# A change to a kernel

A Trainium2 kernel in raw Bass. Each change is traced through the code before it is run; then its result is given, and at the end why.

## The inputs

From the reference program:

~~~python
kernel_name = 'mk_gnn_ffn_d1_gnn_r8_351ed9'
~~~

The reference program's inputs, by name, type and shape:

~~~text
x: float32 [6250, 256]
src: int32 [206250]
dst: int32 [206250]
L0_gnn_W: float32 [4, 256, 64]
L0_gnn_a_src: float32 [4, 64]
L0_gnn_a_dst: float32 [4, 64]
L0_ffn_gate_w: float32 [256, 16]
L0_ffn_gate_b: float32 [16]
L0_ffn_w1: float32 [16, 256, 512]
L0_ffn_b1: float32 [16, 512]
L0_ffn_w2: float32 [16, 512, 256]
L0_ffn_b2: float32 [16, 256]
L0_ffn_gamma: float32 [256]
L0_ffn_beta: float32 [256]
~~~

## The kernel

This version passes the check below. Parts that the changes do not touch are left out, as marked.

~~~python
from contextlib import ExitStack
import concourse.bass as bass
from concourse import mybir
F32 = mybir.dt.float32
I32 = mybir.dt.int32
BF16 = mybir.dt.bfloat16
ALU = mybir.AluOpType
ACT = mybir.ActivationFunctionType
AX = mybir.AxisListType
P = 128
G = 4
RING = 8
# ... lines 13 to 20 left out
BATCH = 3
TINY = 1e-30
RMAX = bass.bass_isa.ReduceOp.max
# ... lines 24 to 29 stand in the diff
    counted = rounds is None
    if counted:
        rounds = (count - head - tail) // unroll
    def peeled(i):
        for stage, lag in stages:
            if 0 <= i - lag and (not counted or i - lag < count):
                stage(i - lag, (i - lag) % unroll, (i - lag) // unroll)
    for i in range(head):
        peeled(i)
    with eng.Fori(0, rounds) as r:
        for u in range(unroll):
            for stage, lag in stages:
                at = head + u - lag
                stage(r * unroll + at, at % unroll, r + at // unroll)
    if counted:
        for i in range(head + rounds * unroll, count + last):
            peeled(i)
        return
    for i in range(last):
        for stage, lag in stages:
# ... lines 50 to 55 stand in the diff
    N, D = out.shape
    HEADS, DH = a_src.shape
    EXPERTS, _, F = w1.shape
    TOP = 2
    NT = -(-N // P)
    REST = N - (NT - 1) * P
    KD = D // P
    FC = F // P
    ROW = D + HEADS
# ... lines 65 to 70 stand in the diff
    FULL_CHUNKS = E // P
    KEPT = NT - 1 - 32
    DR, HEAD = 4, 12
    MOST = (N * TOP + EXPERTS * (P - 1)) // P
    TILES = HEAD + -(-(MOST - HEAD) // DR) * DR
    assert N * TOP // P > HEAD
# ... lines 77 to 81 left out
    def sem(name):
        return nc.alloc_semaphore(name=name)
# ... lines 84 to 89 left out
    with whole:
# ... lines 91 to 102 left out
        iota_f = sb(attention, "iota_f", [P, 512])
# ... lines 104 to 112 left out
        visit_base = sb(graph, "visit_base", [P, VISITS])
        visit_tile = sb(graph, "visit_tile", [1, VISITS], I32)
        visit_group = sb(graph, "visit_group", [1, VISITS], I32)
        visit_word = sb(graph, "visit_word", [1, VISITS], I32)
# ... lines 117 to 119 left out
        BULK = 6
        def bulk_rstd(step, stats, at, ready):
# ... lines 122 to 127 left out
            nc.vector.scalar_tensor_tensor(out=a, in0=b, scalar=1.0 / D, in1=a, op0=ALU.mult, op1=ALU.add).then_inc(ready, 1)
        def stepper(eng, semaphore, base=0):
            count = [0]
            def step(instruction):
                count[0] += 1
                instruction.then_inc(semaphore, 1)
                eng.wait_ge(semaphore, base + count[0])
            return step
        apart = sem("apart")
# ... lines 137 to 139 left out
        PART = (NT - 1) // XC
# ... lines 141 to 155 left out
        with ExitStack() as ctx:
# ... lines 157 to 183 left out
            def _(sp):
# ... lines 185 to 227 left out
            def _(act):
# ... lines 229 to 236 left out
                def root(part, at):
                    act.wait_ge(a_var, part + 1)
                    nc.scalar.activation(rstd[:, at], ln_tmp[:, 0, at], ACT.Sqrt, bias=eps_col[:, 0:1]).then_inc(a_root, 1)
# ... lines 240 to 256 left out
            def _(pool):
# ... lines 258 to 260 left out
                nc.gpsimd.iota(iota_i[:, :], [[1, 512]], base=0, channel_multiplier=0).then_inc(a_const, 1)
                nc.gpsimd.iota(iota_pi[:, :], [[1, 1]], base=0, channel_multiplier=1).then_inc(a_const, 1)
                pool.wait_ge(a_identz, 1)
                nc.gpsimd.affine_select(out=ident[:, :], in_=ident[:, :], compare_op=ALU.not_equal, fill=1.0,
                                        base=0, pattern=[[-1, P]], channel_multiplier=1).then_inc(a_const, 1)
                def arrive(part):
                    pool.wait_ge(a_x[part], 16)
                    pool.sem_inc(a_arrived, 1)
                def arrive_turned(pieces):
                    for i in pieces:
                        pool.wait_ge(a_xT[i], 16)
                        pool.sem_inc(a_turned, 1)
# ... lines 273 to 289 left out
            def _(dve):
# ... lines 291 to 296 left out
                for k in range(2):
                    nc.vector.tensor_tensor(wprod[:, k, :, :], wcat[:, :, 0:D], over(rows_bc[:, k * D:(k + 1) * D].unsqueeze(1), [P, KD, D]),
                                            ALU.mult).then_inc(a_wprod, 1)
# ... lines 300 to 303 left out
                def centre(c):
                    dve.wait_ge(a_sums, 1)
                    nc.vector.scalar_tensor_tensor(out=centred[:, c, :], in0=psW[:, 0:D + 2 * HEADS], scalar=-1.0 / D, in1=wcat[:, c, :],
                                                   op0=ALU.mult, op1=ALU.add).then_inc(a_centred, 1)
# ... lines 308 to 325 left out
                def next_part(t, s, r):
# ... lines 327 to 347 left out
                def find_spread(i, lo, hi):
# ... lines 349 to 351 left out
                    nc.vector.tensor_scalar(spread[:, i, HEADS:SH], spread[:, i, SH:SH + HEADS], -1.0, None, ALU.mult).then_inc(a_spread, 1)
                def aside(t, s, r):
# ... lines 354 to 362 left out
                    if t == TABLES + 3:
# ... lines 364 to 367 left out
                        nc.vector.tensor_scalar(below[:, 0, 0:VISITS], iota_f[:, 0:VISITS], thr[:, 2:3], None, ALU.is_ge).then_inc(a_ge, 1)
                        nc.vector.tensor_scalar(below[:, 1, 0:GROUPS], iota_f[:, 0:GROUPS], thr[:, 1:2], None, ALU.is_gt).then_inc(a_ge, 1)
                    if t == TABLES + 6:
                        dve.wait_ge(a_cnt, 2)
                        step(nc.vector.tensor_scalar(visit_base[:, :], psA[1][:, 0:VISITS], -float(P), None, ALU.mult))
                        step(nc.vector.tensor_copy(visit_tile[:, :], psA[1][0:1, 0:VISITS]))
                        step(nc.vector.scalar_tensor_tensor(out=visit_group[:, :], in0=psA[1][0:1, 0:VISITS], scalar=-1.0,
                                                            in1=iota_f[0:1, 0:VISITS], op0=ALU.mult, op1=ALU.add))
                        step(nc.vector.tensor_scalar(visit_slot[:, :], visit_group[:, :], RING - 1, None, ALU.bitwise_and))
# ... lines 377 to 382 stand in the diff
                    if t == EARLY + 5:
                        dve.wait_ge(a_edges[0], 16)
                        step(nc.vector.tensor_scalar(dst_mod[:, :], dst_raw[:, :], P - 1, None, ALU.bitwise_and))
                        nc.vector.tensor_copy(dst_mod_h[:, :], dst_mod[:, :]).then_inc(a_mod, 1)
                pipeline(dve, NT, PART, PART, [(next_part, 0), (aside, 0), (copy_es, 3)], tail=PART + 1)
# ... lines 388 to 393 left out
                step(nc.vector.tensor_scalar(npass_f[:, 1:2], npass_f[:, 0:1], 1.0 / LEVEL, 1.0, ALU.mult, ALU.add))
                nc.vector.tensor_scalar(npass_i[:, :], npass_f[:, 1:2], float(PASSES_MAX), None, ALU.min).then_inc(a_passes, 1)
# ... lines 396 to 399 left out
            def _(pe):
# ... lines 401 to 405 left out
                def aside(t, s, r):
# ... lines 407 to 411 left out
                    if t == TABLES + 4:
                        pe.wait_ge(a_ge, 2)
                        nc.tensor.matmul(psA[1][:, 0:VISITS], ones[0:NT, :], below[0:NT, 0, 0:VISITS], start=True, stop=True).then_inc(a_cnt, 1)
                        nc.tensor.matmul(psA[2][:, 0:GROUPS], ones[0:NT, :], below[0:NT, 1, 0:GROUPS], start=True, stop=True).then_inc(a_cnt, 1)
# ... lines 416 to 430 left out
        nc.all_engine_barrier()
        b_vstep = sem("b_vstep")
        b_pstep = sem("b_pstep"); b_nodes = sem("b_nodes")
# ... lines 434 to 440 stand in the diff
        b_fstep = sem("b_fstep"); b_rden = sem("b_rden"); b_scaled = sem("b_scaled"); b_added = sem("b_added")
        b_stats = sem("b_stats"); b_var = sem("b_var")
        SETTLED = 3 * PART
# ... lines 444 to 449 stand in the diff
            decided = sb(ctx, "decided", [P, NT, HEADS])
            pass_tmp = sb(ctx, "pass_tmp", [P, NT, HEADS])
            passes_left = sb(ctx, "passes_left", [P, 32])
            rden_b = pass_tmp
            stats_b = decided[:, :, :].rearrange("p t h -> p (t h)")[:, 0:PART * 6].rearrange("p (t c) -> p t c", c=6)
            ring = sb(ctx, "ring", [P, RING, G, ROW])
            es_edge = sb(ctx, "es_edge", [P, 4, G, HEADS])
            S = xs[:, KEPT:KEPT + 2 * SR, :].rearrange("p (s o) c -> p s (o c)", o=2).rearrange("p s (g e) -> p s g e", g=G)
            ST = xs[:, KEPT + 2 * SR:KEPT + 4 * SR, :].rearrange("p (s o) c -> p s (o c)", o=2)
            dst_bc = sb(ctx, "dst_bc", [P, RING, G * P], BF16)
            earg = sb(ctx, "earg", [P, 4, 3, G * HEADS])
            msg = sb(ctx, "msg", [P, SR, G, ROW])
            psE = [ps(ctx, f"psEb{i}") for i in range(SR // 2)]
            psM = [ps(ctx, f"psMb{i}") for i in range(2)]
            psP = [ps(ctx, f"psPb{i}") for i in range(2)]
            def dest_of(s):
                return psE[s // 2][:, (s % 2) * G * SH:(s % 2 + 1) * G * SH]
            block = ctx.enter_context(nc.Block())
            @block.sync
            def _(sp):
                npass = sp.value_load(npass_i[0:1, 0:1], min_val=1, max_val=PASSES_MAX)
                with sp.Fori(0, npass) as k:
# ... lines 472 to 516 stand in the diff
                            nc.gpsimd.indirect_dma_start(ring[:, s, c, :], None, z_table,
# ... lines 518 to 538 stand in the diff
                                                      over(level[:, :].unsqueeze(1), [P, NT, HEADS]), ALU.add))
                    pass_step(nc.vector.scalar_tensor_tensor(out=pass_tmp[:, :, :], in0=pass_tmp[:, :, :], scalar=SLOPE,
                                                             in1=pass_tmp[:, :, :], op0=ALU.mult, op1=ALU.max))
                    pass_step(nc.vector.scalar_tensor_tensor(out=nodes[:, :, HEADS:SH], in0=decided[:, :, :], scalar=FAR,
                                                             in1=pass_tmp[:, :, :], op0=ALU.mult, op1=ALU.add))
# ... lines 544 to 546 left out
                    pass_step(nc.vector.tensor_scalar(passes_left[:, 2:3], passes_left[:, 1:2], -1.0, 1.0, ALU.mult, ALU.add))
                    for h in range(HEADS):
                        nc.vector.tensor_tensor(acc[:, :, h * DH:(h + 1) * DH], acc[:, :, h * DH:(h + 1) * DH],
# ... lines 550 to 601 stand in the diff
                            nc.vector.tensor_scalar(at, at, passes_left[:, 1:2], passes_left[:, 2:3], ALU.mult, ALU.add).then_inc(b_rden, 1)
# ... lines 603 to 669 stand in the diff
                    def weight(v, s, r):
                        n = v - CLOSED - 1 if isinstance(v, int) else -1
# ... lines 672 to 711 stand in the diff
        c_root = sem("c_root"); c_gate = sem("c_gate"); c_xn = sem("c_xn"); c_xT_ps = sem("c_xT_ps")
        c_xT = sem("c_xT"); c_log_ps = sem("c_log_ps"); c_log = sem("c_log"); c_gap = sem("c_gap")
        c_exp = sem("c_exp"); c_strict = sem("c_strict"); c_taken = sem("c_taken"); c_rank = sem("c_rank")
        c_b1 = sem("c_b1"); c_b1_ps = sem("c_b1_ps"); c_iota = sem("c_iota");
        c_valid = sem("c_valid"); c_saved = [sem(f"c_saved{i}") for i in range(4)]
        c_slot = sem("c_slot"); c_low = sem("c_low"); c_eq = sem("c_eq"); c_by_tile = sem("c_by_tile")
        c_x = [sem(f"c_x{i}") for i in range(3)]
        c_past = sem("c_past"); c_past_ps = sem("c_past_ps")
        c_by_part = sem("c_by_part"); c_listed = sem("c_listed")
        with ExitStack() as ctx:
# ... lines 722 to 734 left out
            total = sb(ctx, "total", [P, EXPERTS, NT])
            upto = sb(ctx, "upto", [P, EXPERTS, NT])
            resets = sb(ctx, "resets", [P, EXPERTS, NT])
            reverse_i = sb(ctx, "reverse_i", [P, EXPERTS], I32)
            reverse = sb(ctx, "reverse", [P, EXPERTS])
# ... lines 740 to 745 left out
            iota_h = sb(ctx, "iota_h", [P, P], BF16)
            tile_h = sb(ctx, "tile_h", [P, NT], BF16)
# ... lines 748 to 763 left out
            def _(sp):
                for i, lo in enumerate((KEPT, 2 * PART, 3 * PART)):
                    hi = (i + 2) * PART
                    sp.dma_start(xs[:, lo:hi, :], x[:, lo:hi, :]).then_inc(c_x[i], 16)
# ... lines 768 to 777 left out
            def _(pool):
                nc.gpsimd.iota(reverse_i[:, :], [[-1, EXPERTS]], base=EXPERTS, channel_multiplier=0).then_inc(c_iota, 1)
                nc.gpsimd.memset(valid[:, :], 1.0).then_inc(c_valid, 1)
                pool.wait_ge(c_valid, 1)
                nc.gpsimd.affine_select(out=valid[:, NT - 1:NT], in_=valid[:, NT - 1:NT], compare_op=ALU.is_ge, fill=0.0,
                                        base=REST - 1, pattern=[[0, 1]], channel_multiplier=-1).then_inc(c_iota, 1)
                nc.gpsimd.affine_select(out=strict[:, :], in_=ones[:, :], compare_op=ALU.is_gt, fill=0.0,
                                        base=0, pattern=[[1, P]], channel_multiplier=-1).then_inc(c_strict, 1)
                for landed in c_x:
                    pool.wait_ge(landed, 16)
                    pool.sem_inc(c_arrived, 1)
                for n, (k, lo, hi) in enumerate(LISTS):
# ... lines 790 to 792 left out
                    nc.gpsimd.tensor_tensor(high[:, n % LR, 0:hi - lo, 0, :], high[:, n % LR, 0:hi - lo, 2, :],
                                            over(tile_h[:, lo:hi].unsqueeze(2), [P, hi - lo, TILES]), ALU.mult).then_inc(c_by_tile, 1)
            @block.scalar
            def _(act):
                def root(part, at):
                    if not (isinstance(part, int) and part == 0):
                        act.wait_ge(c_var, part)
                    nc.scalar.activation(rstd[:, at], ln_tmp[:, 0, at], ACT.Sqrt, bias=eps_col[:, 0:1]).then_inc(c_root, 1)
# ... lines 801 to 810 left out
                def weight(t, s, r):
# ... lines 812 to 830 left out
            def _(pe):
# ... lines 832 to 859 left out
                for n, (k, lo, hi) in enumerate(LISTS):
# ... lines 861 to 869 left out
                    rounds = (hi - lo - 2) // 4
# ... lines 871 to 877 left out
            def _(dve):
                step = stepper(dve, c_vstep)
                late = slice(SETTLED, NT)
# ... lines 881 to 883 left out
                def tile_stats(t):
                    nc.vector.bn_stats(stats[:, bass.ds(t, 1), :].rearrange("p o s -> p (o s)"),
                                       xs[:, bass.ds(t, 1), :].rearrange("p o c -> p (o c)")).then_inc(c_stats, 1)
# ... lines 887 to 899 stand in the diff
                    return n, slice(XC * PART, NT) if n == 1 else bass.ds((r + 1) * PART, PART)
                def add_sums(t, s, r):
                    static = isinstance(r, int)
                    if static and r >= XC or s % 2 or s >= 8:
                        return
                    n, _ = part_of(r)
                    if s == 0 and not (static and r == 0):
# ... lines 907 to 913 stand in the diff
                        return
                    at = bass.ds((r + 1) * PART + s // 2 * BATCH, BATCH)
                    nc.vector.tensor_tensor(xs[:, at, :], xs[:, at, :], acc[:, at, 0:D], ALU.add).then_inc(c_added, 1)
                def next_part(t, s, r):
                    static = isinstance(r, int)
# ... lines 919 to 921 left out
                    if s % 2 and s < 8 and (n == PART or s == 1):
                        dve.wait_ge(c_added, r * (PART // BATCH) + s // 2 + 1)
                        for u in range(s // 2 * BATCH, min(s // 2 * BATCH + BATCH, n)):
# ... lines 925 to 931 left out
                def norm(t, s, r):
                    if not early(t, 4):
                        dve.wait_ge(c_xT_ps, t - 3)
                        dve.wait_ge(c_saved[s % 4], 16 * (r * (PART // 4) + s // 4))
                    nc.vector.tensor_scalar(xn[:, s % 4, :], xs[:, bass.ds(t, 1), :].rearrange("p o c -> p (o c)"),
                                            mean[:, bass.ds(t, 1)], rstd[:, bass.ds(t, 1)],
                                            ALU.subtract, ALU.mult).then_inc(c_xn, 1)
                def keep_logit(t, s, r):
# ... lines 940 to 946 stand in the diff
                for k in range(TOP):
                    step(nc.vector.tensor_reduce(top[:, k, :], logits[:, :, :], AX.X, ALU.max))
                    step(nc.vector.tensor_tensor(work[:, :, :], logits[:, :, :], over(top[:, k, :].unsqueeze(2), wide), ALU.is_equal))
                    step(nc.vector.tensor_tensor(work[:, :, :], work[:, :, :], rev, ALU.mult))
                    step(nc.vector.tensor_reduce(best[:, :], work[:, :, :], AX.X, ALU.max))
                    step(nc.vector.tensor_tensor(hot[:, k, :, :], rev, over(best[:, :].unsqueeze(2), wide), ALU.is_equal))
                    if k < TOP - 1:
                        step(nc.vector.scalar_tensor_tensor(out=logits[:, :, :], in0=hot[:, k, :, :], scalar=-FAR,
                                                            in1=logits[:, :, :], op0=ALU.mult, op1=ALU.add))
                nc.vector.tensor_tensor(gap[:, 0, :], top[:, 1, :], top[:, 0, :], ALU.subtract).then_inc(c_gap, 1)
                step(nc.vector.tensor_tensor(taken[:, :, :], hot[:, 0, :, :], hot[:, 1, :, :], ALU.add))
                nc.vector.tensor_tensor(taken[:, :, :], taken[:, :, :], over(valid[:, :].unsqueeze(2), wide), ALU.mult).then_inc(c_taken, 1)
# ... lines 959 to 987 left out
                nc.vector.tensor_scalar(past[:, :], iota_f[0:EXPERTS, 0:TILES], own_end[:, 0:1], None, ALU.is_ge).then_inc(c_past, 1)
# ... lines 989 to 1036 left out
        with ExitStack() as ctx:
# ... lines 1038 to 1050 left out
            def _(sp):
# ... lines 1052 to 1060 left out
            def _(pool):
                def fetch(j, s, r):
# ... lines 1063 to 1065 left out
                    pool.sem_inc(apart, 1)
                    nc.gpsimd.indirect_dma_start(rows_sb[:, s, :], None, norm_rows,
                                                 bass.IndirectOffsetOnAxis(ap=src_sb[:, s, :], axis=0)).then_inc(d_rows[s], 16)
                def put(j, s, r):
                    pool.wait_ge(d_y, j + 1)
                    pool.wait_ge(d_dst, j + 1)
                    pool.sem_inc(apart, 1)
                    nc.gpsimd.indirect_dma_start(pair_rows, bass.IndirectOffsetOnAxis(ap=dst_sb[:, s, :], axis=0),
                                                 y_sb[:, s, :], None).then_inc(d_stored[s], 16)
                rounds = load_rounds(pool)
                pipeline(pool, None, DR, HEAD, [(fetch, 0), (put, DR + 2)], rounds=rounds)
                for s in range(DR):
                    pool.wait_ge(d_stored[s], rounds * 16 + 16 * (HEAD // DR))
                pool.sem_inc(d_done, 1)
            @block.tensor
            def _(pe):
# ... lines 1082 to 1109 left out
            def _(act):
# ... lines 1111 to 1120 left out
                def relu(j, s, r):
# ... lines 1122 to 1125 left out
                    for f in range(FC):
                        last = nc.scalar.activation(hid[:, s % 2, f, :], psH[s % 2][:, f * P:(f + 1) * P], ACT.Relu,
                                                    bias=b1T[:, bass.ds(e, 1), f:f + 1].rearrange("p o f -> p (o f)"))
# ... lines 1129 to 1131 left out
            def _(dve):
# ... lines 1133 to 1164 left out
        with ExitStack() as ctx:
# ... lines 1166 to 1171 left out
            def _(act):
                def root(t, s, r):
                    act.wait_ge(e_var, t + 1)
                    nc.scalar.activation(mv[:, s, 8:9], mv[:, s, 7:8], ACT.Sqrt, bias=eps_col[:, 0:1]).then_inc(e_root, 1)
# ... lines 1176 to 1185 left out
            def _(pe):
# ... lines 1187 to 1199 left out
            def _(dve):
# ... lines 1201 to 1203 left out
                def variance(t, s, r):
                    dve.wait_ge(e_sum, t + 1)
                    dve.sem_inc(apart, 1)
# ... lines 1207 to 1210 left out
                def scale(t, s, r):
                    if not early(t, ER):
                        dve.wait_ge(e_out[s], 16 * r)
                    nc.vector.scalar_tensor_tensor(out=y[:, s, :], in0=psS[s % DG][:, 0:D], scalar=mv[:, s, 6:7], in1=affine[:, 0:D],
                                                   op0=ALU.subtract, op1=ALU.mult).then_inc(e_fin, 1)
# ... lines 1216 to 1218 left out
            def _(pool):
                def spread_second(t, s, r):
                    if not early(t, DG):
                        pool.wait_ge(e_ps, t - DG + 1)
                    nc.gpsimd.tensor_tensor(diag[:, s % DG, 1, :], ident[:, :], over(share[:, 1, bass.ds(t, 1)], [P, P]), ALU.mult).then_inc(e_diag2, 1)
# ... lines 1224 to 1229 left out
            def _(sp):
# ... lines 1231 to 1252 left out
def kernel(**inputs):
# ... lines 1254 to 1280 left out
    for name, a in laid.items():
        a = _np.ascontiguousarray(a)
        arrays[f"in_{name}_dram"] = a
        args.append(nc.dram_tensor(f"in_{name}_dram", a.shape, _mybir.dt.from_np(a.dtype), kind="ExternalInput").ap())
# ... lines 1285 to 1288 left out
~~~

## The check

Each version is built for the chip and then run in the instruction-level simulator with its race detector on. The run must end, and the outputs must be finite and agree with the reference within bounds. A version can fail by a data race, a semaphore race, a deadlock, NaN or inf, wrong values, a read of memory that it has not written, or a refusal by the build. The simulator fills memory that was never written with NaN and refuses most reads of bytes that still belong to an earlier tile. The race detector takes semaphore waits and drains, with what follows from them, as order. Queue order serves between TensorE's matmuls and transposes, except in the row-tile case below; on another engine it does not order a compute instruction's write after an earlier compute instruction's read, whatever the distance. It also counts as data races, when nothing orders them, two engines on one PSUM bank and 32-partition quadrant, reads included; two matmuls from different row tiles of one tiling mode into one bank and quadrant; and two Pool instructions in which different Q7 cores both read or both write the same 16 partitions, the cores being counted from each operand's start partition. A wait on an engine's compute instruction covers its earlier compute instructions. Most reads of SBUF or PSUM bytes last written under another tensor's name are refused, padding included.

## Change 1, to the kernel above

~~~diff
--- before.py
+++ after.py
@@ -24,6 +24,7 @@
 PAD_DST = 1 << 20
 AHEAD = 6
 ZR = 12
+SOON = AHEAD + 1
 def pipeline(eng, count, unroll, head, stages, tail=0, rounds=None):
     last = max(lag for _, lag in stages)
     head = -(-head // unroll) * unroll
@@ -50,6 +51,12 @@
             if i < lag:
                 at = head + i - lag
                 stage(rounds * unroll + at, at % unroll, rounds + at // unroll)
+def written_out(count, unroll, stages):
+    for i in range(count + max(lag for _, lag in stages)):
+        for stage, lag in stages:
+            v = i - lag
+            if 0 <= v < count:
+                stage(v, v % unroll, v // unroll)
 def early(item, depth):
     return isinstance(item, int) and item < depth
 def gnn_moe_kernel(nc, E, x, x_turned, src_cols, dst_cols, dst_flat, dst_last, W, a_src, a_dst, gate_w, gate_b, w1, b1, w2, b2, gamma, beta, out):
@@ -65,6 +72,8 @@
     CHUNKS = -(-E // P)
     GROUPS = -(-CHUNKS // G)
     assert GROUPS * G * P > E
+    TILE_SPAN = 1 << (NT - 1).bit_length()
+    assert GROUPS * RING * TILE_SPAN < 1 << 24
     FULL = E // (G * P)
     VISITS = FULL + NT
     BLOCKS = -(-CHUNKS // P)
@@ -377,6 +386,8 @@
                         step(nc.vector.tensor_copy(visit_word[:, :], visit_slot[:, :]))
                         step(nc.vector.scalar_tensor_tensor(out=visit_word[:, MSG_TO_ACC:VISITS], in0=visit_tile[:, 0:VISITS - MSG_TO_ACC],
                                                             scalar=float(RING), in1=visit_slot[:, MSG_TO_ACC:VISITS], op0=ALU.mult, op1=ALU.add))
+                        step(nc.vector.scalar_tensor_tensor(out=visit_word[:, 0:VISITS - SOON], in0=visit_group[:, SOON:VISITS],
+                                                            scalar=float(RING * TILE_SPAN), in1=visit_word[:, 0:VISITS - SOON], op0=ALU.mult, op1=ALU.add))
                         step(nc.vector.memset(group_free[:, 0:RING], 0))
                         step(nc.vector.tensor_tensor(group_free[:, RING - 1:GROUPS + 1], psA[2][0:1, 0:GROUPS - RING + 2],
                                                      iota_f[0:1, 0:GROUPS - RING + 2], ALU.add))
@@ -434,7 +445,7 @@
         b_landed = [sem(f"b_landed{i}") for i in range(RING)]
         b_group = sem("b_group");
         PAIRED, PAIRS = RING // 2, -(-GROUPS // 2)
-        b_dst = [sem(f"b_dst{i}") for i in range(PAIRED)]; b_rows = sem("b_rows"); b_begun = sem("b_begun")
+        b_dst = [sem(f"b_dst{i}") for i in range(PAIRED)]; b_rows = sem("b_rows"); b_over = sem("b_over"); b_go = sem("b_go")
         b_S = sem("b_S"); b_ST = sem("b_ST")
         b_dest = sem("b_dest"); b_estep = sem("b_estep"); b_arg = sem("b_arg"); b_p = sem("b_p")
         b_msg = sem("b_msg"); b_sum = sem("b_sum"); b_acc = sem("b_acc"); b_es = sem("b_es")
@@ -444,6 +455,8 @@
         CLOSED = VISITS - 1 - (NT - SETTLED)
         assert CLOSED >= 0 and CLOSED + 11 >= 2 * 8 + (VISITS - 2 * 8) // 8 * 8
         SH = 2 * HEADS
+        PASS_STEPS = 8
+        FIN_STEPS = 2 + BULK - 1
         SR = 8
         with ExitStack() as ctx:
             nodes = sb(ctx, "nodes", [P, NT, SH])
@@ -472,45 +485,50 @@
                     def uses(s):
                         return len(range(s, GROUPS, RING))
                     def relay(g, s, r):
-                        sp.wait_ge(b_landed[s], 16 * G * (k * uses(s) + r + 1))
+                        sp.wait_ge(b_landed[s], 16 * G * (r + 1))
                         sp.nop().then_inc(b_group, 1)
                     def load_pair(g, at):
                         sp.dma_start(dst_bc[:, 2 * at:2 * at + 2, :].rearrange("p o f -> p (o f)"),
                                      over(dst_rows[bass.ds(g * (G * P), 2 * G * P)].unsqueeze(0), [P, 2 * G * P])).then_inc(b_dst[at], 16)
                     def replace_pair(g, at):
                         done = sp.value_load(group_free[0:1, bass.ds(g + 1, 1)], min_val=1, max_val=VISITS)
-                        sp.wait_ge(b_ST, k * VISITS + done)
+                        sp.wait_ge(b_ST, done)
                         load_pair(g, at)
                     def relay_pair(at, r):
-                        sp.wait_ge(b_dst[at], 16 * (k * len(range(at, PAIRS, PAIRED)) + r + 1))
+                        sp.wait_ge(b_dst[at], 16 * (r + 1))
                         sp.nop().then_inc(b_rows, 1)
-                    sp.wait_ge(b_begun, k + 1)
                     for at in range(PAIRED):
                         load_pair(2 * at, at)
                     for at in range(PAIRED - 1):
                         relay_pair(at, 0)
-                    rounds = GROUPS // RING - 1
-                    with sp.Fori(0, rounds) as r:
-                        for s in range(RING):
-                            if s % 2 == 0:
-                                relay_pair((s // 2 - 1) % PAIRED, r + (s > 0))
-                            relay(r * RING + s, s, r)
-                            if s % 2:
-                                replace_pair((r + 1) * RING + s - 1, s // 2)
-                    for g in range(rounds * RING, GROUPS):
+                    for g in range(GROUPS):
                         pair = g // 2 + PAIRED - 1
                         if g % 2 == 0 and pair < PAIRS:
                             relay_pair(pair % PAIRED, pair // PAIRED)
                         relay(g, g % RING, g // RING)
                         if g % 2 and g // 2 + PAIRED < PAIRS:
                             replace_pair(g + RING - 1, g // 2 % PAIRED)
+                    for s in range(RING):
+                        sp.wait_ge(b_landed[s], 16 * G * uses(s))
+                    for at in range(PAIRED):
+                        sp.wait_ge(b_dst[at], 16 * len(range(at, PAIRS, PAIRED)))
+                    for done, total in ((b_group, GROUPS), (b_rows, PAIRS), (b_S, VISITS), (b_ST, VISITS), (b_dest, VISITS), (b_estep, 3 * VISITS),
+                                        (b_arg, VISITS), (b_p, VISITS), (b_msg, VISITS + 1), (b_sum, VISITS), (b_acc, VISITS), (b_es, VISITS),
+                                        (b_fstep, FIN_STEPS), (b_rden, 1), (b_scaled, SETTLED), (b_added, PART // BATCH), (b_stats, PART),
+                                        (b_var, 1), (b_pstep, PASS_STEPS), (b_nodes, 1)):
+                        sp.wait_ge(done, total)
+                    sp.wait_ge(b_over, 4 * k + 4)
+                    for done in (*b_landed, *b_dst, b_group, b_rows, b_S, b_ST, b_dest, b_estep, b_arg, b_p, b_msg, b_sum, b_acc, b_es,
+                                 b_fstep, b_rden, b_scaled, b_added, b_stats, b_var, b_pstep, b_nodes):
+                        sp.sem_clear(done)
+                    sp.sem_inc(b_go, 1)
             @block.gpsimd
             def _(pool):
                 npass = pool.value_load(npass_i[0:1, 0:1], min_val=1, max_val=PASSES_MAX)
                 with pool.Fori(0, npass) as k:
                     def gather(g, s, r):
                         done = pool.value_load(group_free[0:1, bass.ds(g, 1)], min_val=0, max_val=VISITS)
-                        pool.wait_ge(b_msg, k * VISITS + done + 1)
+                        pool.wait_ge(b_msg, done + 1)
                         pool.sem_inc(apart, 1)
                         for c in range(G):
                             at = src_idx[:, g * G + c:g * G + c + 1]
@@ -518,21 +536,21 @@
                                                          bass.IndirectOffsetOnAxis(ap=at, axis=0)).then_inc(b_landed[s], 16)
                     for g in range(GROUPS):
                         gather(g, g % RING, g // RING)
+                    pool.sem_inc(b_over, 1)
+                    pool.wait_ge(b_go, k + 1)
             @block.vector
             def _(dve):
                 step = stepper(dve, b_vstep)
-                dve.sem_inc(b_msg, 1)
                 step(nc.vector.tensor_copy(nodes[:, :, 0:HEADS], esed[:, :, HEADS:SH]))
                 step(nc.vector.tensor_copy(passes_left[:, 0:1], npass_i[:, :]))
                 npass = dve.value_load(npass_i[0:1, 0:1], min_val=1, max_val=PASSES_MAX)
                 with dve.Fori(0, npass) as k:
-                    dve.sem_inc(b_begun, 1)
-                    PASS_STEPS = 8
+                    dve.sem_inc(b_msg, 1)
                     made = [0]
                     def pass_step(instruction):
                         made[0] += 1
                         instruction.then_inc(b_pstep, 1)
-                        dve.wait_ge(b_pstep, k * PASS_STEPS + made[0])
+                        dve.wait_ge(b_pstep, made[0])
                     den = acc[:, :, D:ROW]
                     pass_step(nc.vector.tensor_scalar(decided[:, :, :], den, DECIDED, None, ALU.is_ge))
                     pass_step(nc.vector.tensor_tensor(pass_tmp[:, :, :], esed[:, :, HEADS:SH],
@@ -550,52 +568,53 @@
                                                        over(decided[:, :, h:h + 1], [P, NT, DH]), ALU.mult)
                     assert made[0] == PASS_STEPS
                     nc.vector.tensor_tensor(den, den, decided[:, :, :], ALU.mult).then_inc(b_nodes, 1)
-                    dve.wait_ge(b_nodes, k + 1)
+                    dve.wait_ge(b_nodes, 1)
                     dve.sem_inc(apart, 1)
-                    base = k * VISITS
                     def make_ST(v, s, r):
-                        group = dve.value_load(visit_group[0:1, bass.ds(v, 1)], min_val=0, max_val=GROUPS - 1)
+                        if early(v, SOON):
+                            group = dve.value_load(visit_group[0:1, v:v + 1], min_val=0, max_val=GROUPS - 1)
+                        else:
+                            group = (word[0] >> (RING * TILE_SPAN).bit_length() - 1).with_bounds(min_val=0, max_val=GROUPS - 1)
                         slot = group & (RING - 1)
-                        dve.wait_ge(b_rows, k * PAIRS + (group >> 1) + 1)
+                        dve.wait_ge(b_rows, (group >> 1) + 1)
                         if not early(v, SR):
-                            dve.wait_ge(b_dest, base + v - SR + 1)
+                            dve.wait_ge(b_dest, v - SR + 1)
                         nc.vector.tensor_scalar(ST[:, s, :], dst_bc[:, bass.ds(slot, 1), :].rearrange("p o f -> p (o f)"), iota_p[:, 0:1], None, ALU.is_equal).then_inc(b_ST, 1)
                     def one_hot(v, s, r):
-                        dve.wait_ge(b_p, base + v + 1)
+                        dve.wait_ge(b_p, v + 1)
                         if not early(v, SR):
-                            dve.wait_ge(b_sum, base + v - SR + 1)
+                            dve.wait_ge(b_sum, v - SR + 1)
                         nc.vector.tensor_tensor(S[:, s, :, :], over(iota_f[:, 0:P].unsqueeze(1), [P, G, P]),
                                                 over(psP[s % 2][:, G * HEADS:G * HEADS + G].unsqueeze(2), [P, G, P]), ALU.is_equal).then_inc(b_S, 1)
                     def e_add(v, s, r):
-                        dve.wait_ge(b_es, base + v + 1)
+                        dve.wait_ge(b_es, v + 1)
                         both = v + 2 - s % 2
-                        dve.wait_ge(b_dest, base + (min(both, VISITS) if isinstance(v, int) else both))
+                        dve.wait_ge(b_dest, (min(both, VISITS) if isinstance(v, int) else both))
                         dest = dest_of(s).rearrange("p (g c) -> p g c", g=G)
                         nc.vector.tensor_tensor(earg[:, s % 4, 0, :].rearrange("p (g h) -> p g h", g=G),
                                                 es_edge[:, s % 4, :, :], dest[:, :, 0:HEADS], ALU.add).then_inc(b_estep, 1)
                     def e_lrelu(v, s, r):
-                        dve.wait_ge(b_estep, 3 * base + 3 * v + 1)
+                        dve.wait_ge(b_estep, 3 * v + 1)
                         nc.vector.scalar_tensor_tensor(out=earg[:, s % 4, 1, :], in0=earg[:, s % 4, 0, :], scalar=SLOPE,
                                                        in1=earg[:, s % 4, 0, :], op0=ALU.mult, op1=ALU.max).then_inc(b_estep, 1)
                     def e_shift(v, s, r):
-                        dve.wait_ge(b_estep, 3 * base + 3 * v + 2)
+                        dve.wait_ge(b_estep, 3 * v + 2)
                         dest = dest_of(s).rearrange("p (g c) -> p g c", g=G)
                         nc.vector.tensor_tensor(earg[:, s % 4, 2, :].rearrange("p (g h) -> p g h", g=G),
                                                 earg[:, s % 4, 1, :].rearrange("p (g h) -> p g h", g=G),
                                                 dest[:, :, HEADS:SH], ALU.subtract).then_inc(b_estep, 1)
                     def e_clamp(v, s, r):
-                        dve.wait_ge(b_estep, 3 * base + 3 * v + 3)
+                        dve.wait_ge(b_estep, 3 * v + 3)
                         nc.vector.tensor_scalar(earg[:, s % 4, 0, :], earg[:, s % 4, 2, :], 0.0, None, ALU.min).then_inc(b_arg, 1)
-                    FIN_STEPS = 2 + BULK - 1
                     settled = [0]
                     def fin_step(instruction):
                         settled[0] += 1
                         instruction.then_inc(b_fstep, 1)
-                        dve.wait_ge(b_fstep, k * FIN_STEPS + settled[0])
+                        dve.wait_ge(b_fstep, settled[0])
                     def settle(v, s, r):
                         n = v - CLOSED if isinstance(v, int) else -1
                         if n == 0:
-                            dve.wait_ge(b_acc, base + CLOSED + 1)
+                            dve.wait_ge(b_acc, CLOSED + 1)
                             at = rden_b[:, 0:SETTLED, :]
                             fin_step(nc.vector.tensor_scalar(at, acc[:, 0:SETTLED, D:ROW], TINY, None, ALU.max))
                             fin_step(nc.vector.reciprocal(at, at))
@@ -603,67 +622,69 @@
                         m = n - 3
                         if 0 <= m < PART // BATCH:
                             at = slice(m * BATCH, (m + 1) * BATCH)
-                            dve.wait_ge(b_scaled, k * SETTLED + at.stop)
+                            dve.wait_ge(b_scaled, at.stop)
                             nc.vector.scalar_tensor_tensor(out=xs[:, at, :], in0=acc[:, at, 0:D], scalar=passes_left[:, 1:2], in1=xs[:, at, :],
                                                            op0=ALU.mult, op1=ALU.add).then_inc(b_added, 1)
                         m = n - 4
                         if 0 <= m < PART // BATCH:
-                            dve.wait_ge(b_added, k * (PART // BATCH) + m + 1)
+                            dve.wait_ge(b_added, m + 1)
                             for t in range(m * BATCH, (m + 1) * BATCH):
                                 nc.vector.bn_stats(stats_b[:, t, :], xs[:, t, :]).then_inc(b_stats, 1)
                         if n == 5 + PART // BATCH:
-                            dve.wait_ge(b_stats, k * PART + PART)
+                            dve.wait_ge(b_stats, PART)
                             bulk_rstd(fin_step, stats_b, slice(0, PART), b_var)
                             assert settled[0] == FIN_STEPS
                     word = [None]
                     def look_up(v, s, r):
-                        word[0] = dve.value_load(visit_word[0:1, bass.ds(v, 1)], min_val=0, max_val=RING * NT - 1)
+                        word[0] = dve.value_load(visit_word[0:1, v:v + 1], min_val=0, max_val=GROUPS * RING * TILE_SPAN - 1)
                     def message(v, s, r):
                         slot = word[0] & (RING - 1)
-                        dve.wait_ge(b_p, base + v + 1)
+                        dve.wait_ge(b_p, v + 1)
                         nc.vector.tensor_tensor(msg[:, s, :, 0:D].rearrange("p g (h d) -> p g h d", h=HEADS),
                                                 ring[:, bass.ds(slot, 1), :, 0:D].rearrange("p o g (h d) -> p (o g) h d", h=HEADS),
                                                 over(psP[s % 2][:, 0:G * HEADS].rearrange("p (g h) -> p g h", g=G).unsqueeze(3),
                                                      [P, G, HEADS, DH]), ALU.mult).then_inc(b_msg, 1)
                     def accumulate(v, s, r):
                         if isinstance(v, int) and v + MSG_TO_ACC >= VISITS:
-                            tile = dve.value_load(visit_tile[0:1, bass.ds(v, 1)], min_val=0, max_val=NT - 1)
+                            tile = dve.value_load(visit_tile[0:1, v:v + 1], min_val=0, max_val=NT - 1)
                         else:
-                            tile = (word[0] >> (RING.bit_length() - 1)).with_bounds(min_val=0, max_val=NT - 1)
-                        dve.wait_ge(b_sum, base + v + 1)
+                            tile = ((word[0] >> (RING.bit_length() - 1)) & (TILE_SPAN - 1)).with_bounds(min_val=0, max_val=NT - 1)
+                        dve.wait_ge(b_sum, v + 1)
                         if not early(v, 1):
-                            dve.wait_ge(b_acc, base + v)
+                            dve.wait_ge(b_acc, v)
                         at = acc[:, bass.ds(tile, 1), :].rearrange("p o c -> p (o c)")
                         nc.vector.tensor_tensor(at, at, psM[s % 2][:, 0:ROW], ALU.add).then_inc(b_acc, 1)
-                    pipeline(dve, VISITS, SR, 2 * SR, [(settle, 11), (look_up, AHEAD + 1), (e_add, AHEAD), (make_ST, 0), (e_lrelu, AHEAD),
+                    written_out(VISITS, SR, [(settle, 11), (look_up, AHEAD + 1), (e_add, AHEAD), (make_ST, 0), (e_lrelu, AHEAD),
                                                        (accumulate, AHEAD + 1 + MSG_TO_ACC), (e_shift, AHEAD), (one_hot, AHEAD + 1),
                                                        (e_clamp, AHEAD), (message, AHEAD + 1)])
-                    dve.wait_ge(b_acc, base + VISITS)
-                    dve.wait_ge(b_scaled, k * SETTLED + SETTLED)
-                    dve.wait_ge(b_var, k + 1)
+                    dve.wait_ge(b_acc, VISITS)
+                    dve.wait_ge(b_scaled, SETTLED)
+                    dve.wait_ge(b_var, 1)
+                    dve.sem_inc(b_over, 1)
+                    dve.wait_ge(b_go, k + 1)
             @block.scalar
             def _(act):
                 npass = act.value_load(npass_i[0:1, 0:1], min_val=1, max_val=PASSES_MAX)
                 with act.Fori(0, npass) as k:
-                    base = k * VISITS
+                    held = [None]
                     def locate(v, s, r):
-                        group = act.value_load(visit_group[0:1, bass.ds(v, 1)], min_val=0, max_val=GROUPS - 1)
+                        group = held[0]
                         if not early(v, 2):
-                            act.wait_ge(b_msg, base + v)
+                            act.wait_ge(b_msg, v)
                         nc.scalar.activation(psP[s % 2][:, G * HEADS:G * HEADS + G], dst_col[:, bass.ds(group * G, G)], ACT.Identity,
-                                             bias=visit_base[:, bass.ds(v, 1)])
+                                             bias=visit_base[:, v:v + 1])
                     def open_group(v, s, r):
-                        group = act.value_load(visit_group[0:1, bass.ds(v, 1)], min_val=0, max_val=GROUPS - 1)
+                        held[0] = group = act.value_load(visit_group[0:1, v:v + 1], min_val=0, max_val=GROUPS - 1)
                         slot = group & (RING - 1)
-                        act.wait_ge(b_group, k * GROUPS + group + 1)
+                        act.wait_ge(b_group, group + 1)
                         if not early(v, 4):
-                            act.wait_ge(b_arg, base + v - 3)
+                            act.wait_ge(b_arg, v - 3)
                         nc.scalar.copy(es_edge[:, s % 4, :, :],
                                        ring[:, bass.ds(slot, 1), :, D:ROW].rearrange("p o g h -> p (o g) h")).then_inc(b_es, 1)
                     def exponent(v, s, r):
-                        act.wait_ge(b_arg, base + v + 1)
+                        act.wait_ge(b_arg, v + 1)
                         if not early(v, SR):
-                            act.wait_ge(b_sum, base + v - SR + 1)
+                            act.wait_ge(b_sum, v - SR + 1)
                         nc.scalar.activation(msg[:, s, :, D:ROW], earg[:, s % 4, 0, :].rearrange("p (g h) -> p g h", g=G),
                                              ACT.Exp)
                         nc.scalar.activation(psP[s % 2][:, 0:G * HEADS], earg[:, s % 4, 0, :], ACT.Exp).then_inc(b_p, 1)
@@ -672,40 +693,43 @@
                         if not 0 <= n < SETTLED // BATCH:
                             return
                         if n == 0:
-                            act.wait_ge(b_rden, k + 1)
+                            act.wait_ge(b_rden, 1)
                         for t in range(n * BATCH, (n + 1) * BATCH):
                             for h in range(HEADS):
                                 at = acc[:, t, h * DH:(h + 1) * DH]
                                 last = nc.scalar.activation(at, at, ACT.Copy, scale=rden_b[:, t, h:h + 1])
                             last.then_inc(b_scaled, 1)
-                    pipeline(act, VISITS, SR, 2 * SR, [(open_group, AHEAD + 2), (locate, AHEAD + 3), (exponent, AHEAD + 3), (weight, 12)])
+                    written_out(VISITS, SR, [(locate, AHEAD + 3), (open_group, AHEAD + 2), (exponent, AHEAD + 3), (weight, 12)])
+                    act.sem_inc(b_over, 1)
+                    act.wait_ge(b_go, k + 1)
             @block.tensor
             def _(pe):
                 npass = pe.value_load(npass_i[0:1, 0:1], min_val=1, max_val=PASSES_MAX)
                 with pe.Fori(0, npass) as k:
-                    base = k * VISITS
-                    pe.wait_ge(b_nodes, k + 1)
+                    pe.wait_ge(b_nodes, 1)
                     pe.sem_inc(apart, 1)
                     def destination(v, s, r):
-                        tile = pe.value_load(visit_tile[0:1, bass.ds(v, 1)], min_val=0, max_val=NT - 1)
-                        pe.wait_ge(b_ST, base + v + 1)
+                        tile = pe.value_load(visit_tile[0:1, v:v + 1], min_val=0, max_val=NT - 1)
+                        pe.wait_ge(b_ST, v + 1)
                         if s % 2 == 0 and not early(v, SR):
-                            pe.wait_ge(b_arg, base + v - SR + 2)
+                            pe.wait_ge(b_arg, v - SR + 2)
                         for c in range(G):
                             last = nc.tensor.matmul(dest_of(s)[:, c * SH:(c + 1) * SH], ST[:, s, c * P:(c + 1) * P],
                                                     nodes[:, bass.ds(tile, 1), :].rearrange("p o c -> p (o c)"),
                                                     start=True, stop=True)
                         last.then_inc(b_dest, 1)
                     def weigh(v, s, r):
-                        pe.wait_ge(b_msg, base + v + 2)
-                        pe.wait_ge(b_S, base + v + 1)
+                        pe.wait_ge(b_msg, v + 2)
+                        pe.wait_ge(b_S, v + 1)
                         if not early(v, 2):
-                            pe.wait_ge(b_acc, base + v - 1)
+                            pe.wait_ge(b_acc, v - 1)
                         for c in range(G):
                             last = nc.tensor.matmul(psM[s % 2][:, 0:ROW], S[:, s, c, :], msg[:, s, c, :],
                                                     start=c == 0, stop=c == G - 1)
                         last.then_inc(b_sum, 1)
-                    pipeline(pe, VISITS, SR, 2 * SR, [(destination, 0), (weigh, AHEAD + 1)])
+                    written_out(VISITS, SR, [(destination, 0), (weigh, AHEAD + 1)])
+                    pe.sem_inc(b_over, 1)
+                    pe.wait_ge(b_go, k + 1)
         graph.close()
         c_bulk = sem("c_bulk"); c_rden = sem("c_rden"); c_scaled = sem("c_scaled"); c_arrived = sem("c_arrived")
         c_added = sem("c_added"); c_vstep = sem("c_vstep"); c_stats = sem("c_stats"); c_var = sem("c_var")
@@ -887,13 +911,19 @@
                 def invert(part, at, part_step):
                     dve.wait_ge(c_root, part + 1)
                     part_step(nc.vector.reciprocal(rstd[:, at], rstd[:, at]))
-                dve.wait_ge(c_iota, 2)
-                step(nc.vector.tensor_copy(reverse[:, :], reverse_i[:, :]))
-                step(nc.vector.tensor_copy(iota_h[:, :], iota_f[:, 0:P]))
-                step(nc.vector.tensor_scalar(tile_h[:, :], iota_f[:, 0:NT], 1.0, None, ALU.add))
-                step(nc.vector.memset(resets[:, :, :], 1.0))
-                step(nc.vector.memset(resets[:, :, 0:1], 0.0))
                 invert(0, first, step)
+                def setup(t, s, r):
+                    if not isinstance(r, int) or r:
+                        return
+                    if s == 4:
+                        step(nc.vector.tensor_copy(iota_h[:, :], iota_f[:, 0:P]))
+                        nc.vector.tensor_scalar(tile_h[:, :], iota_f[:, 0:NT], 1.0, None, ALU.add)
+                    if s == 6:
+                        step(nc.vector.memset(resets[:, :, :], 1.0))
+                        nc.vector.memset(resets[:, :, 0:1], 0.0)
+                    if s == 9:
+                        dve.wait_ge(c_iota, 2)
+                        step(nc.vector.tensor_copy(reverse[:, :], reverse_i[:, :]))
                 stepping = [None]
                 def part_of(r):
                     n = 1 if isinstance(r, int) and r == XC - 1 else PART
@@ -907,7 +937,7 @@
                         dve.wait_ge(c_arrived, (min(r + 1, len(c_x)) if static else r + 1))
                         dve.wait_ge(c_scaled, NT - SETTLED)
                     if static and r == 0 and s // 2 * BATCH + BATCH > KEPT - PART >= s // 2 * BATCH:
-                        dve.wait_ge(c_arrived, 1)
+                        dve.wait_ge(c_x[0], 16)
                     if n == 1:
                         if s == 0:
                             nc.vector.tensor_tensor(xs[:, NT - 1, :], xs[:, NT - 1, :], acc[:, NT - 1, 0:D], ALU.add).then_inc(c_added, 1)
@@ -940,7 +970,7 @@
                     dve.wait_ge(c_log_ps, t + 1)
                     nc.vector.tensor_tensor(logits[:, bass.ds(t, 1), :].rearrange("p o e -> p (o e)"), psL[s % 2][:, 0:EXPERTS],
                                             gate_row[:, :], ALU.add).then_inc(c_log, 1)
-                pipeline(dve, NT, PART, PART, [(add_sums, 0), (norm, 0), (next_part, 0), (keep_logit, 3)], tail=PART + 1)
+                pipeline(dve, NT, PART, PART, [(add_sums, 0), (norm, 0), (next_part, 0), (setup, 0), (keep_logit, 3)], tail=PART + 1)
                 dve.wait_ge(c_log, NT)
                 rev = over(reverse[:, :].unsqueeze(1), [P, NT, EXPERTS])
                 wide = [P, NT, EXPERTS]
~~~

### Trace

1. Hunks, in order.
 - Helpers: `SOON = AHEAD + 1 = 7`, and `written_out`, a fully unrolled pipeline.
 - Sizes: `TILE_SPAN`, with an assert that words stay under 2^24.
 - Attention: one more step ORs a group field into `visit_word[:, 0:VISITS - SOON]`.
 - Semaphores: `b_begun` goes; `b_over` and `b_go` come.
 - SP: per-pass counts lose `k`; the round loop is unrolled; SP waits on totals, clears 26-odd semaphores and raises `b_go`.
 - Pool, DVE, ACT, PE: counts lose `k`; each ends with `b_over` and a wait on `b_go`.
 - DVE `make_ST` and `accumulate` decode the word; ACT `locate` takes `held[0]` and moves ahead of `open_group`.
 - MoE phase: setup steps move into a `setup` stage; one wait becomes `c_x[0]`.

2. Word packing. `visit_word` is slot, plus `RING*tile` from index `MSG_TO_ACC` on, plus `RING*TILE_SPAN*group[v+7]` for v below `VISITS-7`. NT-1 < TILE_SPAN, since TILE_SPAN is 1 shifted by the bit length of NT-1, so the fields do not overlap. The sum is below GROUPS*RING*TILE_SPAN, asserted under 2^24. The Trainium skill's VectorE page gives fp32 internal arithmetic, with integers exact only below 2^24, so the stored integer is exact. The new operands are SBUF rows on partition 0, written by earlier `step`s that each wait; in-place `in1` is element on element.

3. Decoding. Does `make_ST(v)` see its own group? In iteration i, `look_up` (lag 7) is listed before `make_ST` (lag 0), so the word is that of visit i-7 and its top field is group[i]. For i=0..6 `early(v, SOON)` loads directly. i=7: word 0, group[7]. i=VISITS-1: word VISITS-8, the last index filled. The shift is `(RING*TILE_SPAN).bit_length() - 1`; minus binds tighter than `>>`, so it is log2. `accumulate` at iteration i has v=i-7-MSG_TO_ACC, and the word of v+MSG_TO_ACC carries tile[v]; beyond VISITS the direct load remains. The new mask drops the group bits. `message` masks with RING-1. Correct.

4. `written_out` against `pipeline`. Both run items in the same i order with the same slots v%8 and skip v outside 0..count-1. `settle` and `weight` now get integers everywhere; negative n does nothing, and the old assert kept their work in the tail anyway. `both` is clipped to VISITS. The work matches the old pipeline.

5. ACT reorder. At iteration j: `locate(j-9)`, `open_group(j-8)`, `exponent(j-9)`. `held[0]` was set by `open_group(j-9)` one iteration earlier, and locate comes before the overwrite; at j=VISITS+8 locate uses the group of VISITS-1. Can it deadlock? DVE iteration i needs `open_group(i-6)` and `exponent(i-7)`, both in ACT iteration i+2. Ahead of them stands `locate(i-7)`, which waits `b_msg >= i-7`: one seed plus messages 0..i-9, made by DVE iteration i-2. `exponent(i-7)` needs e_clamp(i-7) of DVE iteration i-1. No cycle. For PSUM, psP[s%2] is rewritten only after message(v-2), whose completion also covers one_hot(v-2), issued before it on DVE.

6. SP unroll. GROUPS relays on `b_group`. Pair relays: PAIRED-1 first, then pairs 3..PAIRS-1 at even g, in all PAIRS. At g=8r+s even, pair=4r+s/2+3, matching the old slot and turn; at odd g, the load at g+7 is the old `(r+1)*RING+s-1`. Loads per slot equal `len(range(at, PAIRS, PAIRED))`. `replace_pair` still waits `b_ST` before overwriting `dst_bc`.

7. Totals. Can one be unreachable, or low enough that an increment comes after the clear?
 - `b_msg`: one seed per pass plus VISITS.
 - `b_estep`: e_add, e_lrelu and e_shift, 3*VISITS. `b_arg` takes e_clamp.
 - `b_ST`, `b_S`, `b_dest`, `b_p`, `b_sum`, `b_acc`, `b_es`: one per visit.
 - `b_fstep`: FIN_STEPS, asserted by `settled`. `b_pstep`: 8, asserted.
 - `b_scaled` SETTLED, `b_added` PART//BATCH, `b_stats` PART, `b_rden`, `b_var` and `b_nodes` 1: the old per-pass strides.
 - `b_landed`: G gathers of 16 per use; `b_dst`: 16 per load.
 Every total is both reachable and the full count.

8. Clears against waits. Could an engine still be waiting when SP clears? Each of the four raises `b_over` after its last wait in program order, and SP needs 4k+4, so none is missing. Increments of instructions in flight are covered by the totals, not by the sequencer's `sem_inc`; this matters because the skill's PSUM page warns that a trailing sequencer increment does not show completion of engine work. New increments start only after `b_go >= k+1`, raised after the clears. `b_over` and `b_go` are never cleared and rise monotonically.

9. Removed `b_begun`. It kept SP's pass-k loads of `dst_bc` after DVE finished pass k-1. SP now waits `b_ST >= VISITS` itself before looping; for pass 0 the `all_engine_barrier` precedes. The `b_msg` seed moved into the loop: Pool's first gathers wait for 1, and DVE raises it without needing Pool. Cross-pass reuse of `nodes`, `ring`, `pass_tmp` (read by ACT as `rden_b`) and `acc` is ordered by totals then `b_go`.

10. MoE setup. `setup` runs only for integer r equal to 0. Stages use s up to 7 for four batches of 3 and `PART // 4`, so PART looks like 12 and s=9 occurs in the head; its definition is partly left out. Inside the Fori r is not an integer; in the tail it is nonzero, so each step is counted once. Do the unstepped writes race? The `tile_h` write is followed by the stepped memset at s=6, and the column memset of `resets` by the stepped copy at s=9; these waits cover earlier DVE instructions, well ahead of the list phase. `reverse` is read after the pipeline; `valid` too, and the `c_iota` wait at s=9 precedes it. Pool raises `c_iota` without DVE. Whether `next_part` steps on `c_vstep` with a fixed base stands in left-out lines.

11. `dve.wait_ge(c_x[0], 16)`: one DMA increments it, and 16 means all data landed by the skill's DMA page. It replaces Pool's relay of the same event, and later parts still wait on `c_arrived`.

12. Weighing. The riskiest new access is the clear of per-pass semaphores that five engines share; it is closed by the totals together with `sp.wait_ge(b_over, 4 * k + 4)` before and `wait_ge(b_go, k + 1)` after. What remains are unseen matters: the step base in the MoE phase, and one more semaphore in all. The printed lines show no fault, so a pass is expected.

Verdict before the run: it passes the check (chance of passing: 80 in 100).

### Result

The version failed with a semaphore race.

~~~text
SemaphoreRace: Pool (I-71451) drains, which waits for semaphore $108  to reach 3200, the software DGE's count for the DMAs it queued on it, but the semaphore is at 0 after being decremented or cleared without a dma_reset: on hardware Pool is still waiting (dma_reset the semaphore before clearing it).
~~~

## Trying a fix

The message says that Pool's drain expects semaphore $108 to reach 3200, the software DGE's count for DMAs that Pool queued, but finds 0 after a clear. In this phase Pool queues only the `gather` DMAs, on `b_landed[s]`: 16 * G = 64 per use, and 3200 / 64 is 50 uses, so $108 is likely one of these eight. The change added `*b_landed` to SP's `sem_clear` loop. SP first waits for `16 * G * uses(s)`, so all data has landed, yet the clear leaves the DGE's own count standing. The repair must keep semaphore and count together. Leaving only `b_landed` uncleared does so with printed forms; `relay` and the total then need the `k * uses(s)` base again. `b_dst` is raised by SP's DMAs, outside the software DGE, and the others by no DMA.

~~~diff
--- before.py
+++ after.py
@@ -486,5 +486,5 @@
                         return len(range(s, GROUPS, RING))
                     def relay(g, s, r):
-                        sp.wait_ge(b_landed[s], 16 * G * (r + 1))
+                        sp.wait_ge(b_landed[s], 16 * G * (k * uses(s) + r + 1))
                         sp.nop().then_inc(b_group, 1)
                     def load_pair(g, at):
@@ -510,5 +510,5 @@
                             replace_pair(g + RING - 1, g // 2 % PAIRED)
                     for s in range(RING):
-                        sp.wait_ge(b_landed[s], 16 * G * uses(s))
+                        sp.wait_ge(b_landed[s], 16 * G * (k * uses(s) + uses(s)))
                     for at in range(PAIRED):
                         sp.wait_ge(b_dst[at], 16 * len(range(at, PAIRS, PAIRED)))
@@ -519,5 +519,5 @@
                         sp.wait_ge(done, total)
                     sp.wait_ge(b_over, 4 * k + 4)
-                    for done in (*b_landed, *b_dst, b_group, b_rows, b_S, b_ST, b_dest, b_estep, b_arg, b_p, b_msg, b_sum, b_acc, b_es,
+                    for done in (*b_dst, b_group, b_rows, b_S, b_ST, b_dest, b_estep, b_arg, b_p, b_msg, b_sum, b_acc, b_es,
                                  b_fstep, b_rden, b_scaled, b_added, b_stats, b_var, b_pstep, b_nodes):
                         sp.sem_clear(done)
~~~

Each `b_landed[s]` now only rises, by 64 * uses(s) a pass, so Pool's drain finds the count that the software DGE holds. Pass k waits above the earlier passes' total, and new gathers still follow `b_go`. The new risk is small: more register expressions in SP's unrolled relays, of a form the passing kernel used. A second fault could have been hidden, in the clear of `b_dst` or in the moved MoE setup steps, whose surroundings are partly left out. Chance of passing: 80 in 100.

The patched version passed the check.

The run confirms that keeping `b_landed` out of the clears cures the fault: its semaphores now rise with the count that Pool's drain expects. No chip ran the patched version. It adds no order; the kept `16 * G * (k * uses(s) + uses(s))` wait repeats what the last relay of each slot already waited for. It gives up the per-pass reset of those eight semaphores, so `k` stays in their waits. No other printed clear covers a semaphore that Pool's DMAs raise.

## Why change 1 failed

The deciding rule comes from the message: a clear of a semaphore on which Pool's DMAs count needs a `dma_reset` first. Before the change `b_landed` was never cleared, and its waits carried `k * uses(s)`, so it rose with the software DGE's count. By the message a chip's Pool would still be waiting, which is a hang; this was not run.

The trace in hindsight. Step 8 went wrong. It asked of `sp.sem_clear(done)` only whether an engine still waited and whether an increment could land late, and step 12 called the clear closed. Step 7 had noted "`b_landed`: G gathers of 16 per use", yet all the cleared semaphores were treated alike. The assumption was that only waits in the kernel's text depend on a value.

The printed `nc.gpsimd.indirect_dma_start` with `.then_inc(b_landed[s], 16)` showed Pool DMAs behind those eight, unlike `b_dst`, which `sp.dma_start` raises and which the patched version still clears. That a drain of Pool compares such a semaphore with a count kept elsewhere stands in no line of the kernel; it had to be known from the checker.

Step 1 also miscounts: the list holds 8 + 4 + 20 = 32 semaphores, not 26-odd, and the word step adds rather than ORs.

To carry over. Where a change replaces counts that grow per pass with a clear of the semaphores, check each one for increments by DMAs issued from Pool: by the message, clearing such a semaphore without a `dma_reset` leaves Pool's drain waiting for the software DGE's count, even when every DMA has landed.
